# A change to a kernel

A Trainium2 kernel in raw Bass. Each change is traced through the code before it is run; then its result is given, and at the end why.

## The inputs

The reference program's inputs, by name, type and shape:

~~~text
x: float32 [3125, 256]
src: int32 [103125]
dst: int32 [103125]
edge_attr_20: float32 [103125, 20]
edge_weight: float32 [103125]
edge_weight_n2: float32 [103125]
L0_gnn_W: float32 [4, 256, 64]
L0_gnn_att_src: float32 [4, 64]
L0_gnn_att_dst: float32 [4, 64]
L0_gnn_bias: float32 [256]
L1_gnn_Wf1: float32 [20, 256]
L1_gnn_bf1: float32 [256]
L1_gnn_Wf2: float32 [256, 256]
L1_gnn_bf2: float32 [256]
L1_gnn_Wu1: float32 [256, 256]
L1_gnn_bu1: float32 [256]
L1_gnn_Wu2: float32 [256, 256]
L1_gnn_bu2: float32 [256]
L1_gnn_gamma: float32 [256]
L1_gnn_beta: float32 [256]
L2_gnn_gamma: float32 [256]
L2_gnn_beta: float32 [256]
L2_gnn_W_in: float32 [256, 256]
L2_gnn_b_in: float32 [256]
L2_gnn_W_out: float32 [256, 256]
L2_gnn_b_out: float32 [256]
L2_gnn_W_x2i: float32 [512, 512]
L2_gnn_b_x2i: float32 [512]
L2_gnn_W_h2h: float32 [256, 512]
L3_gnn_W_g1: float32 [256, 32]
L3_gnn_as_g1: float32 [32]
L3_gnn_ad_g1: float32 [32]
L3_gnn_b_g1: float32 [32]
L3_gnn_W_g2: float32 [32, 32]
L3_gnn_as_g2: float32 [32]
L3_gnn_ad_g2: float32 [32]
L3_gnn_b_g2: float32 [32]
L3_gnn_W_gf: float32 [32, 32]
L3_gnn_b_gf: float32 [32]
L3_gnn_W_m1: float32 [256, 64]
L3_gnn_b_m1: float32 [64]
L3_gnn_g_m1: float32 [64]
L3_gnn_be_m1: float32 [64]
L3_gnn_W_m2: float32 [64, 64]
L3_gnn_b_m2: float32 [64]
L3_gnn_g_m2: float32 [64]
L3_gnn_be_m2: float32 [64]
L3_gnn_W_m3: float32 [64, 32]
L3_gnn_b_m3: float32 [32]
L3_gnn_g_m3: float32 [32]
L3_gnn_be_m3: float32 [32]
L3_gnn_W_f: float32 [32, 256]
L3_gnn_b_f: float32 [256]
~~~

## The kernel

This version passes the check below. Parts that the changes do not touch are left out, as marked.

~~~python
from contextlib import ExitStack
import concourse.bass as bass
from concourse import mybir
F32 = mybir.dt.float32
BF16 = mybir.dt.bfloat16
I32 = mybir.dt.int32
ALU = mybir.AluOpType
ACT = mybir.ActivationFunctionType
AX = mybir.AxisListType.X
N = 3125
E = 103125
D = 256
P = 125
NT = N // P
EC = E // P
# ... lines 16 to 23 stand in the diff
G3 = 32
HID, LAT = 64, 32
NSL = 5
NNI = NT // NSL
SC = 25
SSL = 3
NSS = EC // SC
EPS = 1e-5
BIG = 1e30
# ... lines 33 to 39 stand in the diff
    peeled = min(turns, 2 if deepest else 1)
    for t in range(peeled):
        for s in range(slots):
            for stage, lag in stages:
# ... lines 44 to 54 left out
def first(it):
    return isinstance(it, int) and it == 0
def gnn_kernel(nc, x, src, dst, edge_attr_20, edge_weight, edge_weight_n2, w, out):
    ctx = ExitStack()
    with ctx:
        def sb(name, shape, dt=F32):
            return ctx.enter_context(nc.sbuf_tensor(name, shape, dt))
# ... lines 62 to 72 left out
        t_g1 = dram("table_gat1", (N, G3 + 1))
        t_g2 = dram("table_gat2", (N, G3 + 1))
# ... lines 75 to 92 left out
        as_e = view(o_r1, LANES, T * HEADS).rearrange("p (t h) -> p t h", h=HEADS)
# ... lines 94 to 99 left out
        keep3 = arena[:, :].rearrange("p (t f) -> p t f", f=G3 + 1)
# ... lines 101 to 115 left out
        def upper(rows, n):
            o_up[0] += n
            assert o_up[0] <= AR
            return view(o_up[0] - n, rows, n)
# ... lines 120 to 126 stand in the diff
        wtmp = upper(LANES, D)
        iota_i = sb("iota_i", [LANES, LANES], I32)
        iota = sb("iota", [LANES, LANES])
        idn = sb("idn", [LANES, LANES])
# ... lines 131 to 137 stand in the diff
        posi = sb("posi", [P, SSL, SC], I32)
        pay = sb("pay", [LANES, SLOTS, TG * S_REC])
        pay_d = pay[:, :, 0:TG * D_REC].rearrange("p s (j c) -> p s j c", c=D_REC)
        pay_s = pay[:, :, :].rearrange("p s (j c) -> p s j c", c=S_REC)
        idxi = sb("idxi", [LANES, SLOTS, TG], I32)
        oh = sb("onehot", [LANES, SLOTS, TG, P])
        ohb = sb("onehot_mask", [LANES, SLOTS, TG, P], BF16)
# ... lines 145 to 147 left out
        hidT = wide[:, :].rearrange("p (s c e) -> p s c e", s=2, c=2)
        stage = wide[0:P, 0:SSL * SC * S_REC].rearrange("p (s e) -> p s e", s=SSL)
        gu = wide[:, 0:NSL * 2 * P].rearrange("p (s c n) -> p s c n", s=NSL, c=2)
# ... lines 151 to 156 stand in the diff
        hg3 = sb("hg3", [LANES, SLOTS, TG, G3 + 1])
        msg3 = sb("msg3", [LANES, 2, TG, G3 + 1])
        acc3 = sb("acc3", [P, NT, G3 + 1])
        tb3 = sb("tb3", [P, NT, G3 + 2])
        den = sb("den", [P, NT, HEADS])
        own = sb("own", [P, NT, HEADS])
# ... lines 163 to 182 left out
        ps = [ctx.enter_context(nc.psum_tensor(f"ps{n}", [128, 512], F32)) for n in range(8)]
        def turned_at(sl, rows=LANES, banks=3):
            return ps[sl % banks][0:rows, 0:2 * P].rearrange("p (c n) -> p c n", c=2)
# ... lines 186 to 189 left out
        PH = [
            dict(kind=MAX, order="d", heads=HEADS, width=HEADS, table=t_as, ring=hg3),
            dict(kind=SUM, order="d", heads=HEADS, width=D, table=t_h, ring=hg, acc=acc0),
# ... lines 193 to 211 stand in the diff
            "score_step": {SUM: 4},
            "exp_ready": {SUM: 1},
            "msg_ready": {SUM: 1, FILT: 2},
            "hidden": {FILT: 1},
            "hidden_act": {FILT: 1},
            "filtered": {FILT: 2},
        }
        esem = {n: sem(n) for n in RATES}
        loaded = [sem(f"loaded{s}") for s in range(SLOTS)]
        gathered = [sem(f"gathered{s}") for s in range(SLOTS)]
# ... lines 222 to 226 left out
        def wait_for(eng, k, name, it, sl, c=0, back=0):
            if sl < back:
                if first(it):
                    return
                it, sl = it - 1, sl + SLOTS
            r = RATES[name][PH[k]["kind"]]
            eng.wait_ge(esem[name], before(k, name) + r * SLOTS * it + r * (sl - back) + (c or r))
        def wait_loaded(eng, k, it, sl):
            eng.wait_ge(loaded[sl], 16 * NI * k + 16 * (it + 1))
        def wait_gathered(eng, k, it, sl):
            eng.wait_ge(gathered[sl], gathers_before(k) + 16 * TG * (it + 1))
        def phase_begins(eng, k):
# ... lines 239 to 249 stand in the diff
        st_ld = [sem(f"st_ld{n}") for n in range(SSL)]
        scat = [sem(f"scat{n}") for n in range(SSL)]
        SCAT1 = 16 * SC * (NSS // SSL)
        NODE = dict(a=(0, 1, 2, 3, 5), t=(0, 2, 3, 4, 5, 8, 9), c=(0, 2, 3, 4, 5, 8, 9), m=(0, 3, 5, 6, 7, 8, 9),
# ... lines 254 to 267 left out
        def nwait(eng, name, it, sl, back=0, c=0):
# ... lines 269 to 280 left out
        once = {kind: sem(kind) for kind in ONCE}
        def wait_once(eng, kind, name):
            eng.wait_ge(once[kind], ONCE[kind].index(name) + 1)
# ... lines 284 to 287 left out
        def flat(ap):
            return ap.rearrange("p a f -> p (a f)")
# ... lines 290 to 336 left out
        def _(sp):
            for to, frm in ((ints, dst), (ints2, src), (ew, edge_weight), (ew2, edge_weight_n2)):
                sp.dma_start(to, frm.rearrange("(p e) -> p e", e=EC)).then_inc(s["in_edges"], 16)
# ... lines 340 to 343 left out
            for to, frm in W_LOADS:
                sp.dma_start(to, frm).then_inc(s["w_small"], 16)
            av = edge_attr_20.rearrange("(p e) c -> p e c", e=EC)
            def attr(it, sl):
                sp.wait_ge(scat[sl], SCAT1 + 16 * SC * it)
                sp.sem_inc(s["sp_go"], 1)
                sp.dma_start(stage[:, sl, :].rearrange("p (e c) -> p e c", c=S_REC)[:, :, 0:RB],
                             av[:, bass.ds(SSL * SC * it + SC * sl, SC), :]).then_inc(st_ld[sl], 16)
# ... lines 352 to 355 left out
            def edge_loads(k):
                ph = PH[k]
                phase_begins(sp, k)
                def load(it, sl):
                    wait_for(sp, k, "onehot", it, sl, back=SLOTS)
                    sp.sem_inc(s["sp_go"], 1)
                    if ph["table"] is not None:
                        wait_for(sp, k, "idx_ready", it, sl, back=SLOTS)
                        sp.sem_inc(s["sp_go"], 1)
                    if ph["kind"] == FILT:
                        wait_for(sp, k, "turned", it, sl, back=SLOTS)
                        sp.sem_inc(s["sp_go"], 1)
                    to, frm = (pay_d, vd) if ph["order"] == "d" else (pay_s, vs)
# ... lines 369 to 373 left out
            sp.dma_start(by_node(t_as), tab[:, :, D:D + HEADS]).then_inc(s["table_ready"], 16)
# ... lines 375 to 390 left out
            sp.wait_ge(esem["acc_done"], before(4, "acc_done"))
            sp.dma_start(by_node(d_aout), r1).then_inc(s["spill"], 16)
            edge_loads(4)
            sp.wait_ge(esem["acc_done"], before(5, "acc_done"))
# ... lines 395 to 407 left out
            sp.dma_start(by_node(t_g1), tb3[:, :, 0:G3 + 1]).then_inc(s["table_ready"], 16)
# ... lines 409 to 413 left out
            sp.dma_start(by_node(t_g2), tb3[:, :, 0:G3 + 1]).then_inc(s["table_ready"], 16)
# ... lines 415 to 425 left out
            sp.wait_ge(esem["acc_done"], before(9, "acc_done"))
# ... lines 427 to 431 left out
        def _(pool):
            nc.gpsimd.memset(fill_s, 0.0)
            nc.gpsimd.memset(fill_d, 0.0).then_inc(s["pool_go"], 1)
            pool.wait_ge(s["pool_go"], 1)
# ... lines 436 to 442 stand in the diff
            pool.wait_ge(s["consts"], 1)
            nc.gpsimd.affine_select(out=idn[:, :], in_=idn[:, :], compare_op=ALU.not_equal, fill=1.0,
                                    base=0, pattern=[[-1, LANES]], channel_multiplier=1).then_inc(s["consts"], 1)
            nc.gpsimd.affine_select(out=utri[:, :], in_=utri[:, :], compare_op=ALU.is_ge, fill=1.0,
                                    base=0, pattern=[[-1, P]], channel_multiplier=1).then_inc(s["consts"], 1)
            def scatter(order, rec, dest):
                n0 = 0 if order == "d" else NSS
# ... lines 450 to 460 left out
            pool.wait_ge(s["blank"], 2 * 16 * (T // FILL))
            scatter("d", D_REC, slots_d)
            scatter("s", S_REC, slots_s)
            def gathers(k):
                ph = PH[k]
                phase_begins(pool, k)
                def step(it, sl):
# ... lines 468 to 477 stand in the diff
                        pool.indirect_dma_start(
                            ph["ring"][:, sl, j, 0:ph["width"]], None, ph["table"],
                            bass.IndirectOffsetOnAxis(ap=idxi[:, sl, j:j + 1], axis=0))\
                            .then_inc(gathered[sl], 16)
                skewed(pool, NI, SLOTS, [(step, 0)])
# ... lines 483 to 496 left out
        def _(act):
            A = nc.scalar.activation
            def stage_copies(order):
                aux, rec, off = (aux_d, D_REC, 0) if order == "d" else (aux_s, S_REC, RB)
                done = 0 if order == "d" else SCAT1
                act.wait_ge(s["sorted_" + order], 1)
                def step(it, sl):
                    if done or not first(it):
                        act.wait_ge(scat[sl], done + 16 * SC * it)
                    span = bass.ds(SSL * SC * it + SC * sl, SC)
                    A(stage[:, sl, 0:SC * rec].rearrange("p (e c) -> p e c", c=rec)[:, :, off:off + 4],
                      aux[:, span, :], ACT.Copy)
                    A(posi[:, sl, :], pos[order][:, span], ACT.Copy).then_inc(s["stage_cp"], 1)
# ... lines 510 to 525 left out
            def own_weight(H, name):
                wait_once(act, "maxima", name)
                A(own[:, :, 0:H], own[:, :, 0:H], ACT.Exp).then_inc(once["own_weight"], 1)
# ... lines 529 to 533 left out
            tiles(act, (to_ring("a0", "t0"), 0), (table0, 3))
            def edges(k):
                ph = PH[k]
                kind, H, width = ph["kind"], ph.get("heads"), ph["width"]
                phase_begins(act, k)
                def indices(it, sl):
# ... lines 540 to 542 left out
                    A(idxi[:, sl, :], pay_d[:, sl, :, D_IDX] if ph["order"] == "d" else pay_s[:, sl, :, S_IDX],
                      ACT.Copy).then_inc(esem["idx_ready"], 1)
                def keep(it, sl):
                    wait_gathered(act, k, it, sl)
                    to = as_e if H == HEADS else keep3
                    A(to[:, bass.ds(TG * SLOTS * it + TG * sl, TG), :], hg3[:, sl, :, 0:width], ACT.Copy)\
                        .then_inc(esem["kept"], 1)
                def turn_copy(it, sl):
                    wait_for(act, k, "turned", it, sl)
                    if kind == SUM:
                        wait_for(act, k, "dst_terms", it, sl, back=2)
                        A(ot[0:P, sl % 2, :, :], ps[4 + sl % 2][0:P, :].rearrange("p (j e) -> p j e", j=TG),
                          ACT.Copy).then_inc(esem["turn_copied"], 1)
                    else:
                        wait_for(act, k, "hidden", it, sl, back=2)
                        A(rT[:, sl % 2, :], ps[4][0:RB + 1, :], ACT.Copy).then_inc(esem["turn_copied"], 1)
                def exps(it, sl):
                    wait_for(act, k, "score_step", it, sl)
                    wait_for(act, k, "scattered", it, sl, back=2)
                    A((msg if H == HEADS else msg3)[:, sl % 2, :, width:width + H], arg[:, sl % 2, :, 0:H],
                      ACT.Exp).then_inc(esem["exp_ready"], 1)
                def silu(it, sl):
                    wait_for(act, k, "hidden", it, sl)
                    wait_for(act, k, "filtered", it, sl, back=2)
# ... lines 567 to 573 stand in the diff
            wait_once(act, "taken", "h0")
            edges(0)
            own_weight(HEADS, "adm0")
            edges(1)
            def h1(it, sl):
                normalised(it, sl, flat(r1[:, bass.ds(tile_no(it, sl), 1), :])).then_inc(nsem("a1"), 1)
# ... lines 580 to 582 left out
            def agg(it, sl):
                nwait(act, "t2", it, sl, back=NSL)
                A(hs[:, sl, :], flat(r0[:, bass.ds(tile_no(it, sl), 1), :]), ACT.Copy).then_inc(nsem("a2"), 1)
# ... lines 586 to 596 left out
            act.wait_ge(esem["acc_done"], before(3, "acc_done"))
# ... lines 598 to 617 left out
            def a_in(it, sl):
                nwait(act, "t4", it, sl, back=NSL)
                A(ai[:, sl, :], flat(r1[:, bass.ds(tile_no(it, sl), 1), :]), ACT.Copy).then_inc(nsem("i4"), 1)
# ... lines 621 to 631 left out
            act.wait_ge(esem["acc_done"], before(5, "acc_done"))
            tiles(act, (a_in, 0), (a_turned, 0), (gates, 1))
            def bias_stage(name, got, to, frm, bias):
                def stage_(it, sl):
                    nwait(act, got, it, sl)
                    A(to[:, rows_of(tile_no(it, sl))], frm(sl), ACT.Identity, bias=bias).then_inc(nsem(name), 1)
                return stage_
            def norm_relu(n, to, rows):
                norm_ready(f"bn{n}", bsc[0:rows, 0:1])
                A(to, to, ACT.Relu, bias=bsh[0:rows, 0:1], scale=bsc[0:rows, 0:1]).then_inc(once["relu"], 1)
# ... lines 642 to 675 left out
        def _(pe):
            MM = nc.tensor.matmul
# ... lines 678 to 695 left out
            def table(name, got, freed_by, wide_w, width):
                def stage_(it, sl):
                    nwait(pe, got, it, sl)
                    nwait(pe, freed_by, it, sl, back=NSL)
                    for c in range(2):
                        last = MM(ps[3 + sl][0:P, 0:width], tT[:, sl, c, :], wide_w[:, c, :],
                                  start=(c == 0), stop=(c == 1))
                    last.then_inc(nsem(name), 1)
                return stage_
# ... lines 705 to 714 stand in the diff
                total = width + (H if kind == SUM else 0)
                phase_begins(pe, k)
# ... lines 717 to 732 stand in the diff
                    for j in range(TG):
                        last = nc.tensor.transpose(ps[4 + sl % 2][0:P, j * LANES:(j + 1) * LANES],
                                                   oh[:, sl, j, :], idn[:, :])
                    last.then_inc(esem["turned"], 1)
# ... lines 737 to 744 stand in the diff
                    last.then_inc(esem["dst_terms"], 1)
                def sums(it, sl):
                    if kind == WSUM:
                        wait_for(pe, k, "onehot", it, sl)
                        wait_gathered(pe, k, it, sl)
# ... lines 750 to 764 stand in the diff
                    for j in range(TG):
                        last = nc.tensor.transpose(ps[4][0:RB + 1, j * LANES:(j + 1) * LANES],
                                                   pay_s[:, sl, j, 0:RB + 1], idn[:, :])
                    last.then_inc(esem["turned"], 1)
                def hidden(it, sl):
                    wait_for(pe, k, "turn_copied", it, sl)
                    wait_for(pe, k, "hidden_act", it, sl, back=1)
                    for c in range(2):
                        last = MM(ps[5 + c][:, :], wf1[:, c * LANES:(c + 1) * LANES], rT[:, sl % 2, :],
                                  start=True, stop=True)
                    last.then_inc(esem["hidden"], 1)
                def filt(it, sl):
                    wait_for(pe, k, "hidden_act", it, sl)
                    for half in range(2):
                        wait_for(pe, k, "msg_ready", it, sl, c=half + 1, back=1)
                        for j in (2 * half, 2 * half + 1):
                            to = ps[2 + half][:, D * (j % 2):D * (j % 2 + 1)]
                            for c in range(2):
                                MM(to, hidT[:, sl % 2, c, j * LANES:(j + 1) * LANES], wf2[:, c, :],
                                   start=(c == 0), stop=False)
                            last = MM(to, ones3[:, :], bf2p[:, :], start=False, stop=True)
                        last.then_inc(esem["filtered"], 1)
# ... lines 787 to 793 stand in the diff
            wait_once(pe, "maxima", "adm0")
            edges(1)
            edges(2)
            def mlp(name, got, freed_by, weight, source, to):
# ... lines 798 to 868 left out
            wait_once(pe, "maxima", "adm5")
# ... lines 870 to 877 left out
            wait_once(pe, "maxima", "adm7")
# ... lines 879 to 884 left out
            def last3(it, sl):
                nwait(pe, "f9", it, sl)
                MM(ps[3 + sl][0:P, 0:D], onT[:, sl, :], wf[:, :], start=True, stop=True).then_inc(nsem("o9"), 1)
            tiles(pe, (turn("t9", "q9", "c9", G3), 0), (latent, 1), (last3, 2))
        @block.vector
        def _(dve):
            V = nc.vector
            links = [0]
            def link(ins):
                links[0] += 1
                ins.then_inc(s["link"], 1)
                dve.wait_ge(s["link"], links[0])
            V.memset(ones3[:, :], 1.0)
            V.memset(wm2[:, HID:], 0.0)
            V.memset(wm3[:, LAT:], 0.0)
            V.memset(wgf[:, LAT:], 0.0)
# ... lines 901 to 908 stand in the diff
            def split(n, high, low):
                link(V.tensor_scalar(ints, n, 1.0 / P, None, ALU.mult))
                link(V.tensor_copy(high, ints))
                for op, add in ((ALU.is_ge, ALU.add), (ALU.is_lt, ALU.subtract)):
                    link(V.scalar_tensor_tensor(low, high, -float(P), n, ALU.mult, ALU.add))
                    link(V.tensor_scalar(adj, low, float(P) if op == ALU.is_ge else 0.0, None, op))
                    link(V.tensor_tensor(high, high, adj, add))
                link(V.scalar_tensor_tensor(low, high, -float(P), n, ALU.mult, ALU.add))
            def at(order_aux, c):
# ... lines 918 to 929 left out
            def chain(ins, per, i, c):
                ins.then_inc(s["sort_step"], 1)
                dve.wait_ge(s["sort_step"], steps[0] + per * i + c)
            def sort(order, n):
                h = hi[order]
                with dve.Fori(0, NT) as b:
                    chain(V.tensor_scalar(mask, h, iota[0:P, bass.ds(b, 1)], None, ALU.is_equal), 2, b, 1)
                    chain(V.tensor_reduce(cnt[:, bass.ds(b, 1)], mask, AX, ALU.add), 2, b, 2)
# ... lines 938 to 953 stand in the diff
                with dve.Fori(0, NT) as b:
                    chain(V.tensor_scalar(mask, h, iota[0:P, bass.ds(b, 1)], None, ALU.is_equal), 3, b, 1)
                    chain(V.tensor_tensor_scan(scan, mask, mask, base[:, bass.ds(b, 1)], ALU.add, ALU.bypass),
                          3, b, 2)
                    dve.sem_inc(s["sort_go"], 1)
                    chain(V.copy_predicated(rank, mask.bitcast(I32), scan), 3, b, 3)
                steps[0] += 3 * NT
                link(V.tensor_scalar(ints, rank, -1.0, None, ALU.add))
# ... lines 962 to 965 left out
                V.scalar_tensor_tensor(pos[order], scan, float(T), rank, ALU.mult, ALU.add)\
                    .then_inc(s["sorted_" + order], 1)
                dve.wait_ge(s["sorted_" + order], 1)
# ... lines 969 to 986 left out
            def layernorm(n):
                with dve.Fori(0, NT) as i:
                    V.bn_stats(flat(lst[:, bass.ds(i, 1), :]), flat(xs[:, bass.ds(i, 1), :])).then_inc(s["ln_stats"], 1)
# ... lines 990 to 997 left out
                V.tensor_scalar(lrstd[:, :], lvar[:, :], EPS, None, ALU.add).then_inc(once["variance"], 1)
# ... lines 999 to 1002 left out
            def turn_copy(name, got, freed_by, rows=LANES, chunks=2, banks=3):
# ... lines 1004 to 1011 left out
            tiles(dve, (turn_copy("c0", "t0", "m0"), 0))
            all_tiles(dve, "o0")
            V.tensor_copy(adm[:, :, 0:HEADS], tab[:, :, D + HEADS:TABW])
            V.tensor_copy(acc0[:, :, 0:D], tab[:, :, 0:D])
# ... lines 1016 to 1024 stand in the diff
                dorder = ph["order"] == "d"
                payload, c_lo, c_w = (pay_d, D_LO, D_W) if dorder else (pay_s, S_LO, S_W)
                phase_begins(dve, k)
# ... lines 1028 to 1077 stand in the diff
                        wait_for(dve, k, "scattered", it, sl, back=2)
                        if H == HEADS:
                            wait_gathered(dve, k, it, sl)
                            for j in range(TG):
                                last = V.tensor_tensor(
                                    msg[:, sl % 2, j, 0:D].rearrange("p (h f) -> p h f", h=H),
                                    hg[:, sl, j, :].rearrange("p (h f) -> p h f", h=H),
                                    msg[:, sl % 2, j, D:D + H].unsqueeze(2).to_broadcast([LANES, H, FH]), ALU.mult)
# ... lines 1086 to 1089 left out
                        last.then_inc(esem["msg_ready"], 1)
                        return
                    wait_gathered(dve, k, it, sl)
                    wait_for(dve, k, "scattered", it, sl, back=2)
                    for half in range(2):
                        wait_for(dve, k, "filtered", it, sl, c=half + 1)
                        V.tensor_tensor(msg[:, sl % 2, 2 * half:2 * half + 2, 0:D],
                                        ps[2 + half][:, :].rearrange("p (j f) -> p j f", j=2),
# ... lines 1098 to 1111 stand in the diff
                m, a, o = adm[:, :, H:2 * H], adm[:, :, 0:H], own[:, :, 0:H]
                V.tensor_tensor(o, o, a, ALU.add)
                link(V.tensor_tensor(m, mx[:, :, 0:H], a, ALU.add))
                V.scalar_tensor_tensor(o, o, SLOPE, o, ALU.mult, ALU.max)
                link(V.scalar_tensor_tensor(m, m, SLOPE, m, ALU.mult, ALU.max))
                V.tensor_tensor(o, o, m, ALU.subtract).then_inc(once["maxima"], 1)
# ... lines 1118 to 1120 left out
            for h in range(HEADS):
                rows = acc0[:, :, h * FH:(h + 1) * FH]
# ... lines 1123 to 1135 left out
            V.tensor_tensor(xs, xs, r1, ALU.add).then_inc(once["taken"], 1)
# ... lines 1137 to 1146 left out
            def batchnorm(n, stats, gamma, beta, rows=LANES, chunks=2):
# ... lines 1148 to 1152 left out
                V.tensor_scalar(sc, mv[0:rows, 0:chunks, 1], EPS, None, ALU.add).then_inc(once["variance"], 1)
# ... lines 1154 to 1157 left out
                V.tensor_tensor(sh, beta, sh, ALU.subtract).then_inc(once["norm"], 1)
            tiles(dve, (turn_copy("c2", "t2", "p2", banks=2), 0), (node_stats("j2", "y2", r1T), 3))
            batchnorm(1, "j2", cols[:, 4:6], cols[:, 6:8])
            def x_add(name, got, at_):
                def stage_(it, sl):
                    nwait(dve, got, it, sl)
                    xt = flat(xs[:, bass.ds(tile_no(it, sl), 1), :])
                    V.tensor_tensor(xt, xt, at_(sl)[0:P, 0:D], ALU.add).then_inc(nsem(name), 1)
# ... lines 1166 to 1177 left out
            def feat_bias(it, sl):
# ... lines 1179 to 1181 left out
                V.tensor_tensor(fio[:, sl, :], ps[3 + sl][0:P, :], bias_io[:, :], ALU.add).then_inc(nsem("f3"), 1)
# ... lines 1183 to 1188 left out
            def blend(it, sl):
# ... lines 1190 to 1193 left out
                for c, (a, b, op) in enumerate(((h_, ng, ALU.subtract), (o, ig, ALU.mult), (o, ng, ALU.add))):
                    if c:
                        nwait(dve, "d4", it, sl, c=c)
                    ins = V.tensor_tensor(o, a, b, op).then_inc(nsem("d4"), 1)
# ... lines 1198 to 1213 left out
            def attention(k, n):
# ... lines 1215 to 1224 left out
                rows = acc3[:, :, 0:G3]
# ... lines 1226 to 1232 left out
            def blend3(it, sl):
# ... lines 1234 to 1238 left out
                V.scalar_tensor_tensor(onT[0:LAT, sl, :], latT[:, rows_of(tile_no(it, sl))], 0.5,
                                       tT[0:LAT, sl, 1, :], ALU.mult, ALU.add).then_inc(nsem("f9"), 1)
            def x_out(it, sl):
                nwait(dve, "w9", it, sl)
                dve.wait_ge(nsem(f"ld9_{sl}"), 16 * (it + 1))
                V.tensor_tensor(r1[:, sl, :], r1[:, sl, :], hs[:, sl, :], ALU.add).then_inc(nsem("y9"), 1)
# ... lines 1245 to 1268 left out
~~~

## The check

Each version is built for the chip and then run in the instruction-level simulator with its race detector on. The run must end, and the outputs must be finite and agree with the reference within bounds. A version can fail by a data race, a semaphore race, a deadlock, NaN or inf, wrong values, a read of memory that it has not written, or a refusal by the build. The simulator fills memory that was never written with NaN and refuses most reads of bytes that still belong to an earlier tile.

## Change 1, to the kernel above

~~~diff
--- before.py
+++ after.py
@@ -16,8 +16,9 @@
 LANES = 128
 TG = 4
 SLOTS = 4
-T = -(-((E + NT * (LANES - 1)) // LANES) // (TG * SLOTS)) * TG * SLOTS
-NG = T // TG
+GE = TG * LANES
+NG = -(-((E + NT * (GE - 1)) // GE) // SLOTS) * SLOTS
+T = NG * TG
 NI = NG // SLOTS
 RB = 20
 HEADS, FH = 4, 64
@@ -33,7 +34,7 @@
 SLOPE = 0.2
 D_IDX, D_LO, D_W, D_REC = 0, 1, 2, 4
 S_ONE, S_IDX, S_LO, S_W, S_REC = RB, RB + 1, RB + 2, RB + 3, RB + 4
-MAX, SUM, FILT, WSUM = "max", "sum", "filter", "weighted sum"
+MAX, MAX1, SUM, FILT, WSUM = "max", "max of one head", "sum", "filter", "weighted sum"
 def skewed(eng, turns, slots, stages):
     deepest = max(lag for _, lag in stages)
     assert deepest < slots
@@ -120,7 +121,7 @@
         FILL = T // 16
         fill_s = upper(LANES, FILL * S_REC).rearrange("p (t c) -> p t c", c=S_REC)
         fill_d = upper(LANES, FILL * D_REC).rearrange("p (t c) -> p t c", c=D_REC)
-        tile_i, tile_f, bsum = upper(1, T).bitcast(I32), upper(1, T), upper(1, T)
+        group_i, group_f, bsum = upper(1, NG).bitcast(I32), upper(1, NG), upper(1, NG)
         ints, ints2 = upper(P, EC).bitcast(I32), upper(P, EC).bitcast(I32)
         att = upper(LANES, 2 * D).rearrange("p (n f) -> p n f", n=2)
         att3 = upper(LANES, 4 * G3).rearrange("p (n f) -> p n f", n=4)
@@ -131,7 +132,7 @@
         idn4 = sb("idn4", [LANES, HEADS, LANES], BF16)
         ones = sb("ones", [LANES, LANES])
         utri = sb("utri", [P, P])
-        bkt = {"d": sb("bucket_d", [1, T], I32), "s": sb("bucket_s", [1, T], I32)}
+        bkt = {"d": sb("bucket_d", [1, NG], I32), "s": sb("bucket_s", [1, NG], I32)}
         cnt, base = sb("cnt", [P, NT]), sb("base", [P, NT])
         tot_i, til_i = sb("tot_i", [LANES, NT], I32), sb("til_i", [LANES, NT], I32)
         til, ends, start = (sb(n, [LANES, NT]) for n in ("til", "ends", "start"))
@@ -151,6 +152,7 @@
         aT = wide[:, 0:4 * P].rearrange("p (c n) -> p c n", c=4)
         gT = wide[:, 4 * P:8 * P].rearrange("p (c n) -> p c n", c=4)
         tm = sb("tm", [P, SLOTS, TG, HEADS])
+        tm2 = sb("tm2", [P, SLOTS, HEADS])
         mx = sb("mx", [P, NT, HEADS])
         adm = sb("adm", [P, NT, 2 * HEADS])
         arg = sb("arg", [LANES, 2, TG, HEADS])
@@ -193,19 +195,19 @@
             dict(kind=FILT, order="s", width=D, table=t_x1, ring=hg, acc=r0),
             dict(kind=WSUM, order="s", width=D, table=t_fo, ring=hg, acc=r1),
             dict(kind=WSUM, order="d", width=D, table=t_fi, ring=hg, acc=r1),
-            dict(kind=MAX, order="d", heads=1, width=G3 + 1, table=t_g1, ring=hg3),
+            dict(kind=MAX1, order="d", heads=1, width=G3 + 1, table=t_g1, ring=hg3),
             dict(kind=SUM, order="d", heads=1, width=G3, table=None, acc=acc3),
-            dict(kind=MAX, order="d", heads=1, width=G3 + 1, table=t_g2, ring=hg3),
+            dict(kind=MAX1, order="d", heads=1, width=G3 + 1, table=t_g2, ring=hg3),
             dict(kind=SUM, order="d", heads=1, width=G3, table=None, acc=acc3),
         ]
-        ALL = (MAX, SUM, FILT, WSUM)
+        ALL = (MAX, MAX1, SUM, FILT, WSUM)
         RATES = {
             "idx_ready": dict.fromkeys(ALL, 1),
             "onehot": dict.fromkeys(ALL, 1),
-            "scattered": dict.fromkeys(ALL, TG),
-            "acc_done": dict.fromkeys(ALL, TG),
-            "reduced": {MAX: TG},
-            "kept": {MAX: 1},
+            "scattered": dict.fromkeys(ALL, 1) | {MAX: TG},
+            "acc_done": dict.fromkeys(ALL, 1),
+            "reduced": {MAX: TG + 1, MAX1: 1},
+            "kept": {MAX: 1, MAX1: 1},
             "turned": {SUM: 1, FILT: 1},
             "turn_copied": {SUM: 1, FILT: 1},
             "dst_terms": {SUM: 1},
@@ -239,11 +241,12 @@
             if k:
                 eng.wait_ge(esem["acc_done"], before(k, "acc_done"))
                 eng.wait_ge(esem["kept"], before(k, "kept"))
-        def sum_at(k, j):
+        def sum_at(k, sl):
             ph = PH[k]
-            if ph["kind"] == FILT:
-                return ps[j // 2][0:P, D * (j % 2):D * (j % 2 + 1)]
-            return ps[j][0:P, 0:ph["width"] + (ph["heads"] if ph["kind"] == SUM else 0)]
+            return ps[sl % (2 if ph["kind"] == FILT else 4)][
+                0:P, 0:ph["width"] + (ph["heads"] if ph["kind"] == SUM else 0)]
+        def sum_banks(k):
+            return 2 if PH[k]["kind"] == FILT else 4
         s = {n: sem(n) for n in """consts consts_v w_small in_edges in_x filled blank w_late ln_stats link sort_step sort_go
              cnt_ready prefix_ready stage_cp sorted_d sorted_s att_ready table_ready table_spare spill lat_in
              pool_go sp_go parts_in""".split()}
@@ -436,7 +439,7 @@
             nc.gpsimd.memset(fill_s[:, :, S_LO], -1.0)
             nc.gpsimd.memset(fill_d[:, :, D_LO], -1.0).then_inc(s["filled"], 1)
             nc.gpsimd.iota(iota_i[:, :], pattern=[[1, LANES]], base=0, channel_multiplier=0)
-            nc.gpsimd.iota(tile_i, pattern=[[1, T]], base=0, channel_multiplier=0)
+            nc.gpsimd.iota(group_i, pattern=[[1, NG]], base=0, channel_multiplier=0)
             nc.gpsimd.memset(idn[:, :], 0.0)
             nc.gpsimd.memset(utri[:, :], 0.0)
             nc.gpsimd.memset(ones[:, :], 1.0).then_inc(s["consts"], 1)
@@ -468,10 +471,10 @@
                     wait_for(pool, k, "idx_ready", it, sl)
                     pool.sem_inc(s["pool_go"], 1)
                     if not first(it):
-                        if ph["kind"] == MAX:
+                        if ph["kind"] in (MAX, MAX1):
                             wait_for(pool, k, "kept", it, sl, back=SLOTS)
                             pool.sem_inc(s["pool_go"], 1)
-                        wait_for(pool, k, "scattered" if ph["kind"] in (MAX, WSUM) else "msg_ready",
+                        wait_for(pool, k, "scattered" if ph["kind"] in (MAX, MAX1, WSUM) else "msg_ready",
                                  it, sl, back=SLOTS)
                         pool.sem_inc(s["pool_go"], 1)
                     for j in range(TG):
@@ -567,7 +570,7 @@
                     A(hidT[:, sl % 2, 0, :], ps[5][:, :], ACT.Silu)
                     A(hidT[:, sl % 2, 1, :], ps[6][:, :], ACT.Silu).then_inc(esem["hidden_act"], 1)
                 stages = [(indices, 0)] if ph["table"] is not None else []
-                stages += {MAX: [(keep, 3)], SUM: [(turn_copy, 0), (exps, 1)],
+                stages += {MAX: [(keep, 3)], MAX1: [(keep, 3)], SUM: [(turn_copy, 0), (exps, 1)],
                            FILT: [(turn_copy, 0), (silu, 1)], WSUM: []}[kind]
                 skewed(act, NI, SLOTS, stages)
             act.wait_ge(s["table_ready"], 32)
@@ -705,10 +708,9 @@
             pe.wait_ge(s["w_small"], 16 * len(W_LOADS))
             pe.wait_ge(s["att_ready"], 1)
             tiles(pe, (turn("t0", "a0", "c0"), 0), (table("m0", "c0", "o0", wx0, TABW), 1))
-            def bucket(k, it, sl, j):
-                at = TG * SLOTS * it + TG * sl + j
-                return pe.value_load(bkt[PH[k]["order"]][0:1, bass.ds(at, 1)] if not isinstance(at, int)
-                                     else bkt[PH[k]["order"]][0:1, at:at + 1], min_val=0, max_val=NT - 1)
+            def bucket(k, it, sl):
+                g = SLOTS * it + sl
+                return pe.value_load(bkt[PH[k]["order"]][0:1, bass.ds(g, 1)], min_val=0, max_val=NT - 1)
             def edges(k):
                 ph = PH[k]
                 kind, H, width = ph["kind"], ph.get("heads"), ph["width"]
@@ -717,16 +719,22 @@
                 def maxima(it, sl):
                     wait_for(pe, k, "onehot", it, sl)
                     wait_gathered(pe, k, it, sl)
-                    a0 = 0 if H == HEADS else G3
+                    if kind == MAX1:
+                        wait_for(pe, k, "reduced", it, sl, back=SLOTS)
                     for j in range(TG):
-                        wait_for(pe, k, "reduced", it, sl, c=j + 1, back=1)
-                        MM(ps[j][0:P, 0:H * LANES], ohb[:, sl, j, :],
+                        if kind == MAX:
+                            wait_for(pe, k, "reduced", it, sl, c=j + 1, back=1)
+                        to = ps[j if kind == MAX else sl][0:P, :]
+                        c0 = 0 if kind == MAX else j * LANES
+                        MM(to[:, c0:c0 + H * LANES], ohb[:, sl, j, :],
                            idn4[:, 0:H, :].rearrange("p h e -> p (h e)"), start=True, stop=False)
                         for h in range(H):
-                            last = MM(ps[j][0:P, h * LANES:(h + 1) * LANES],
-                                      hg3[:, sl, j, a0 + h:a0 + h + 1].to_broadcast([LANES, P]), idn[:, :],
+                            a = width - H + h
+                            last = MM(to[:, c0 + h * LANES:c0 + (h + 1) * LANES],
+                                      hg3[:, sl, j, a:a + 1].to_broadcast([LANES, P]), idn[:, :],
                                       start=False, stop=(h == H - 1))
-                        last.then_inc(esem["scattered"], 1)
+                        if kind == MAX or j == TG - 1:
+                            last.then_inc(esem["scattered"], 1)
                 def turn_onehot(it, sl):
                     wait_for(pe, k, "onehot", it, sl)
                     wait_for(pe, k, "turn_copied", it, sl, back=2)
@@ -737,8 +745,8 @@
                 def dst_terms(it, sl):
                     wait_for(pe, k, "turn_copied", it, sl)
                     wait_for(pe, k, "score_step", it, sl, back=2)
+                    b = bucket(k, it, sl)
                     for j in range(TG):
-                        b = bucket(k, it, sl, j)
                         last = MM(ps[6 + sl % 2][:, 2 * HEADS * j:2 * HEADS * j + 2 * H],
                                   ot[0:P, sl % 2, j, :], flat(adm[:, bass.ds(b, 1), 0:2 * H]),
                                   start=True, stop=True)
@@ -750,15 +758,15 @@
                         rows = hg[:, sl, :, :]
                     else:
                         rows = (msg if total > G3 + 1 else msg3)[:, sl % 2, :, 0:total]
+                    wait_for(pe, k, "acc_done", it, sl, back=sum_banks(k))
+                    if kind == SUM:
+                        wait_for(pe, k, "msg_ready", it, sl)
                     for j in range(TG):
-                        if kind == SUM and j == 0:
-                            wait_for(pe, k, "msg_ready", it, sl)
                         if kind == FILT and j % 2 == 0:
                             wait_for(pe, k, "msg_ready", it, sl, c=j // 2 + 1)
-                        if kind != FILT or j % 2 == 0:
-                            wait_for(pe, k, "acc_done", it, sl, c=j + 1 + (kind == FILT), back=1)
-                        MM(sum_at(k, j), oh[:, sl, j, :], rows[:, j, :], start=True, stop=True)\
-                            .then_inc(esem["scattered"], 1)
+                        last = MM(sum_at(k, sl), oh[:, sl, j, :], rows[:, j, :],
+                                  start=(j == 0), stop=(j == TG - 1))
+                    last.then_inc(esem["scattered"], 1)
                 def turn_attr(it, sl):
                     wait_loaded(pe, k, it, sl)
                     wait_for(pe, k, "turn_copied", it, sl, back=1)
@@ -787,7 +795,7 @@
                 if kind == FILT:
                     pe.wait_ge(s["parts_in"], 48)
                 skewed(pe, NI, SLOTS,
-                       {MAX: [(maxima, 0)], WSUM: [(sums, 0)],
+                       {MAX: [(maxima, 0)], MAX1: [(maxima, 0)], WSUM: [(sums, 0)],
                         SUM: [(turn_onehot, 0), (dst_terms, 1), (sums, 2)],
                         FILT: [(turn_attr, 0), (hidden, 1), (filt, 2), (sums, 3)]}[kind])
             edges(0)
@@ -901,8 +909,9 @@
             V.memset(onT[LAT:LAT + 1, :, :], 1.0)
             dve.wait_ge(s["consts"], 3)
             V.tensor_copy(iota[:, :], iota_i[:, :])
-            V.tensor_copy(tile_f, tile_i)
-            link(V.tensor_copy(idn4[:, :, :], idn[:, :].unsqueeze(1).to_broadcast([LANES, HEADS, LANES])))
+            V.tensor_copy(group_f, group_i)
+            link(V.tensor_scalar(idn4[:, :, :], idn[:, :].unsqueeze(1).to_broadcast([LANES, HEADS, LANES]),
+                                 -BIG, None, ALU.mult))
             dve.wait_ge(s["in_edges"], 64)
             V.tensor_copy(n_d, ints)
             link(V.tensor_copy(n_s, ints2))
@@ -938,16 +947,16 @@
                 steps[0] += 2 * NT
                 dve.sem_inc(s["cnt_ready"], 1)
                 dve.wait_ge(s["prefix_ready"], n)
-                link(V.tensor_scalar(tot_i[:, :], ps[0][:, 64:64 + NT], float(LANES - 1), None, ALU.add))
-                link(V.tensor_scalar(til_i[:, :], tot_i[:, :], 7, None, ALU.logical_shift_right))
+                link(V.tensor_scalar(tot_i[:, :], ps[0][:, 64:64 + NT], float(GE - 1), None, ALU.add))
+                link(V.tensor_scalar(til_i[:, :], tot_i[:, :], GE.bit_length() - 1, None, ALU.logical_shift_right))
                 link(V.tensor_copy(til[:, :], til_i[:, :]))
                 link(V.tensor_tensor_scan(ends[:, :], til[:, :], til[:, :], 0.0, ALU.add, ALU.bypass))
                 link(V.tensor_tensor(start[:, :], ends[:, :], til[:, :], ALU.subtract))
-                link(V.scalar_tensor_tensor(base[:, :], start[0:P, :], float(LANES), ps[0][0:P, 0:NT],
+                link(V.scalar_tensor_tensor(base[:, :], start[0:P, :], float(GE), ps[0][0:P, 0:NT],
                                             ALU.mult, ALU.add))
                 link(V.memset(bsum, 0.0))
                 with dve.Fori(1, NT) as b:
-                    chain(V.scalar_tensor_tensor(bsum, tile_f, start[0:1, bass.ds(b, 1)], bsum,
+                    chain(V.scalar_tensor_tensor(bsum, group_f, start[0:1, bass.ds(b, 1)], bsum,
                                                  ALU.is_ge, ALU.add), 1, b, 0)
                 steps[0] += NT - 1
                 link(V.tensor_copy(bkt[order][:, :], bsum))
@@ -1016,9 +1025,9 @@
             V.tensor_copy(mx[:, :, :], tab[:, :, D:D + HEADS])
             V.tensor_copy(own[:, :, :], tab[:, :, D:D + HEADS]).then_inc(once["taken"], 1)
             wait_once(dve, "taken", "h0")
-            def bucket(k, it, sl, j):
-                at_ = TG * SLOTS * it + TG * sl + j
-                return dve.value_load(bkt[PH[k]["order"]][0:1, bass.ds(at_, 1)], min_val=0, max_val=NT - 1)
+            def bucket(k, it, sl):
+                g = SLOTS * it + sl
+                return dve.value_load(bkt[PH[k]["order"]][0:1, bass.ds(g, 1)], min_val=0, max_val=NT - 1)
             def edges(k):
                 ph = PH[k]
                 kind, H, width = ph["kind"], ph.get("heads"), ph["width"]
@@ -1028,50 +1037,57 @@
                 def onehots(it, sl):
                     wait_loaded(dve, k, it, sl)
                     wait_for(dve, k, "scattered", it, sl, back=SLOTS)
-                    for j in range(TG):
-                        low = payload[:, sl, j, c_lo:c_lo + 1]
-                        if kind == MAX:
-                            last = V.tensor_scalar(ohb[:, sl, j, :], iota[:, 0:P], low, -BIG,
-                                                   ALU.not_equal, ALU.mult)
-                        elif kind == WSUM:
-                            last = V.tensor_scalar(oh[:, sl, j, :], iota[:, 0:P], low,
+                    lows = payload[:, sl, :, c_lo:c_lo + 1].to_broadcast([LANES, TG, P])
+                    nodes = iota[:, 0:P].unsqueeze(1).to_broadcast([LANES, TG, P])
+                    if kind in (MAX, MAX1):
+                        last = V.tensor_tensor(ohb[:, sl, :, :], nodes, lows, ALU.not_equal)
+                    elif kind == WSUM:
+                        for j in range(TG):
+                            last = V.tensor_scalar(oh[:, sl, j, :], iota[:, 0:P], payload[:, sl, j, c_lo:c_lo + 1],
                                                    payload[:, sl, j, c_w:c_w + 1], ALU.is_equal, ALU.mult)
-                        else:
-                            last = V.tensor_scalar(oh[:, sl, j, :], iota[:, 0:P], low, None, ALU.is_equal)
+                    else:
+                        last = V.tensor_tensor(oh[:, sl, :, :], nodes, lows, ALU.is_equal)
                     last.then_inc(esem["onehot"], 1)
                 def maxima(it, sl):
-                    for j in range(TG):
-                        wait_for(dve, k, "scattered", it, sl, c=j + 1)
-                        V.tensor_reduce(tm[:, sl, j, 0:H], ps[j][0:P, 0:H * LANES]
-                                        .rearrange("p (h e) -> p h e", h=H), AX, ALU.max)\
+                    if kind == MAX:
+                        for j in range(TG):
+                            wait_for(dve, k, "scattered", it, sl, c=j + 1)
+                            V.tensor_reduce(tm[:, sl, j, 0:H], ps[j][0:P, 0:H * LANES]
+                                            .rearrange("p (h e) -> p h e", h=H), AX, ALU.max)\
+                                .then_inc(esem["reduced"], 1)
+                        wait_for(dve, k, "reduced", it, sl, c=TG)
+                        V.tensor_reduce(tm2[:, sl, 0:H], tm[:, sl, :, 0:H].rearrange("p j h -> p h j"), AX, ALU.max)\
                             .then_inc(esem["reduced"], 1)
-                    for j in range(TG):
-                        wait_for(dve, k, "reduced", it, sl, c=j + 1)
-                        added_before(it, sl, j)
-                        m = flat(mx[:, bass.ds(bucket(k, it, sl, j), 1), 0:H])
-                        V.tensor_tensor(m, m, tm[:, sl, j, 0:H], ALU.max).then_inc(esem["acc_done"], 1)
-                def added_before(it, sl, j):
-                    if not (first(it) and sl == 0 and j == 0):
-                        if j:
-                            wait_for(dve, k, "acc_done", it, sl, c=j)
-                        else:
-                            wait_for(dve, k, "acc_done", it, sl, back=1)
-                def scores(it, sl):
+                    else:
+                        wait_for(dve, k, "scattered", it, sl)
+                        V.tensor_reduce(tm2[:, sl, 0:1], ps[sl][0:P, :], AX, ALU.max).then_inc(esem["reduced"], 1)
+                    b = bucket(k, it, sl)
+                    wait_for(dve, k, "reduced", it, sl)
+                    wait_for(dve, k, "acc_done", it, sl, back=1)
+                    m = flat(mx[:, bass.ds(b, 1), 0:H])
+                    V.tensor_tensor(m, m, tm2[:, sl, 0:H], ALU.max).then_inc(esem["acc_done"], 1)
+                def terms(sl, which):
+                    t = ps[6 + sl % 2][:, 0:2 * HEADS * TG].rearrange("p (j c) -> p j c", j=TG)
+                    return t[:, :, which * H:(which + 1) * H]
+                def score0(it, sl):
                     wait_for(dve, k, "dst_terms", it, sl)
-                    if H == HEADS:
-                        source = as_e[:, bass.ds(TG * SLOTS * it + TG * sl, TG), :]
-                    else:
-                        source = keep3[:, bass.ds(TG * SLOTS * it + TG * sl, TG), G3:G3 + 1]
-                    terms = ps[6 + sl % 2][:, 0:2 * HEADS * TG].rearrange("p (j c) -> p j c", j=TG)
+                    wait_for(dve, k, "exp_ready", it, sl, back=2)
+                    span = bass.ds(TG * SLOTS * it + TG * sl, TG)
+                    source = as_e[:, span, :] if H == HEADS else keep3[:, span, G3:G3 + 1]
+                    V.tensor_tensor(arg[:, sl % 2, :, 0:H], source, terms(sl, 0), ALU.add)\
+                        .then_inc(esem["score_step"], 1)
+                def score1(it, sl):
                     a = arg[:, sl % 2, :, 0:H]
-                    wait_for(dve, k, "exp_ready", it, sl, back=2)
-                    V.tensor_tensor(a, source, terms[:, :, 0:H], ALU.add).then_inc(esem["score_step"], 1)
                     wait_for(dve, k, "score_step", it, sl, c=1)
                     V.scalar_tensor_tensor(a, a, SLOPE, a, ALU.mult, ALU.max).then_inc(esem["score_step"], 1)
+                def score2(it, sl):
+                    a = arg[:, sl % 2, :, 0:H]
                     wait_for(dve, k, "score_step", it, sl, c=2)
-                    V.tensor_tensor(a, a, terms[:, :, H:2 * H], ALU.min).then_inc(esem["score_step"], 1)
+                    V.tensor_tensor(a, a, terms(sl, 1), ALU.min).then_inc(esem["score_step"], 1)
+                def score3(it, sl):
+                    a = arg[:, sl % 2, :, 0:H]
                     wait_for(dve, k, "score_step", it, sl, c=3)
-                    V.tensor_tensor(a, a, terms[:, :, H:2 * H], ALU.subtract).then_inc(esem["score_step"], 1)
+                    V.tensor_tensor(a, a, terms(sl, 1), ALU.subtract).then_inc(esem["score_step"], 1)
                 def messages(it, sl):
                     if kind == SUM:
                         wait_for(dve, k, "exp_ready", it, sl)
@@ -1098,14 +1114,16 @@
                                         hg[:, sl, 2 * half:2 * half + 2, :], ALU.mult)\
                             .then_inc(esem["msg_ready"], 1)
                 def adds(it, sl):
-                    for j in range(TG):
-                        wait_for(dve, k, "scattered", it, sl, c=j // 2 * 2 + 2 if kind == FILT else j + 1)
-                        added_before(it, sl, j)
-                        a = flat(ph["acc"][:, bass.ds(bucket(k, it, sl, j), 1), :])
-                        V.tensor_tensor(a, a, sum_at(k, j), ALU.add).then_inc(esem["acc_done"], 1)
+                    b = bucket(k, it, sl)
+                    wait_for(dve, k, "scattered", it, sl)
+                    wait_for(dve, k, "acc_done", it, sl, back=1)
+                    a = flat(ph["acc"][:, bass.ds(b, 1), :])
+                    V.tensor_tensor(a, a, sum_at(k, sl), ALU.add).then_inc(esem["acc_done"], 1)
                 skewed(dve, NI, SLOTS,
-                       {MAX: [(onehots, 0), (maxima, 1)], WSUM: [(onehots, 0), (adds, 2)],
-                        SUM: [(onehots, 0), (scores, 1), (messages, 2), (adds, 3)],
+                       {MAX: [(onehots, 0), (maxima, 1)], MAX1: [(onehots, 0), (maxima, 1)],
+                        WSUM: [(onehots, 0), (adds, 2)],
+                        SUM: [(score0, 1), (onehots, 0), (score1, 1), (messages, 2), (score2, 1), (adds, 3),
+                              (score3, 1)],
                         FILT: [(onehots, 0), (messages, 2), (adds, 3)]}[kind])
                 dve.wait_ge(esem["acc_done"], before(k + 1, "acc_done"))
             def bounds(H, name):
~~~

### Trace

1. The hunks, in order.
   - Constants: `GE = 512`, `NG`, `T = NG * TG`. Padding is now per group of four tiles, not per tile.
   - `MAX1` kind added.
   - `group_i, group_f, bsum` have `NG` entries instead of `T`.
   - `bkt` has `NG` entries.
   - New buffer `tm2`.
   - `PH` 6 and 8 become `MAX1`. `RATES` for `scattered`, `acc_done`, `reduced` and `kept` change.
   - `sum_at(k, sl)` gives one bank per group; `sum_banks` is 4, or 2 for FILT.
   - Pool: iota over `NG`, gather waits name `MAX1`.
   - ACT: stage table gains `MAX1`.
   - PE: `bucket` per group, `maxima`, `dst_terms`, `sums`, stage table.
   - DVE: `idn4` holds `-BIG`, prefix sums in groups, `onehots` as one instruction except for WSUM, `maxima`, scores split into four stages, `adds` per group, new stage order.

2. Sizes. E + 25 × 511 = 103125 + 12775 = 115900; divided by 512 gives 226.4, so 227 groups, rounded to a multiple of 4: NG = 228, NI = 57, T = 912. Before, E + 25 × 127 = 106300 gave 831 tiles, rounded to 832. `FILL = 912 // 16 = 57` and `T // FILL = 16`, so the fill blocks still tile T exactly. `as_e` takes 912 × 4 = 3648 columns. `keep3` needs 912 × 33 = 30096 floats. The sizing of the arena (`AR`) and several other buffers is among the lines left out, so no total can be formed; `bkt` shrinks by 2 × (832 − 228) × 4 = 4832 bytes, which offsets part of the growth.

3. Prefix sums. `tot_i` adds 511, and `GE.bit_length() - 1` is 10 − 1 = 9, the right shift for 512. `base` multiplies `start` by 512, and `bsum` compares `group_f` with starts counted in groups. The three agree. `group_f` is written before the `link` that closes with `idn4`. That link waits for the `idn4` instruction, which VectorE runs after the `group_f` copy, so the wait covers `group_f` too before its first reader.

4. MAX phase 0. Is the new rate of 5 for `reduced` met by its waits? For group (0,0) DVE increments it once per j (values 1 to 4) and then once for `tm2` (5). PE waits at group 1, j = 0 for 5 × 0 + 5 × (1 − 1) + 1 = 1, which is the reduce that read `ps[0]`. At slot 0 of turn 1 the target is 5 × 4 × 0 + 5 × 3 + 1 = 16, the first reduce of group 3. `tm2` waits for c = 4, and the final max waits for the full 5. The counts match. `tm2[:, sl]` is rewritten four groups later, after `acc_done` with `back=1` has ordered its reader.

5. Values of the masks. `ohb` is 1 where the node differs, and `idn4` holds −1e30 on the diagonal, so the product puts −1e30 on non-matching entries and 0 on the matching one; the fp32 matmul then adds the score. The values stay those of the old mask. `lows` is `[128, 4, 1]` broadcast to `[128, 4, 125]`, and `nodes` is broadcast over j: shapes agree, and both inputs are SBUF tensors starting at partition 0.

6. MAX1 phases. All four j of a group go into 128-column parts of `ps[sl]`. Each j opens with `start=True`. The Trainium skill states in its PSUM page that such a matmul clears the status bits over the whole bank, but not the data. Part j − 1 is already finished when part j starts, so no later accumulation onto it is lost. The bank is freed by `wait_for(pe, k, "reduced", it, sl, back=SLOTS)`. That suspicion is closed by the order of the loop over j.

7. `sums`. One accumulation of four matmuls goes to `ps[sl % 4]`, with `start` at j = 0 and `stop` at j = 3. `acc_done` with `back=4` at group 4 asks for 4 × 1 + (0 − 4 + 0) + 1 = 1 through the turn shift (it = 0, sl = 4, sl − back = 0), that is, the add of group 0. SUM uses banks 0 to 3 here, 4 and 5 for `turned`, 6 and 7 for `dst_terms`. FILT uses banks 0 and 1 for sums, 2 and 3 for `filt`, 4 for `turned`, 5 and 6 for `hidden`. No bank is shared.

8. SUM stage order, phase 1, the first SUM phase. DVE was `[(onehots, 0), (scores, 1), (messages, 2), (adds, 3)]`; now it is `(score0, 1), (onehots, 0), (score1, 1), ...`. PE is unchanged: `(turn_onehot, 0), (dst_terms, 1), (sums, 2)`. The printed loop `for stage, lag in stages:` issues stages in list order within a slot, and a lag delays a stage by that number of steps. Does `score0` in front of `onehots` still find its input?
   - DVE step 0: `score0` has no group yet; `onehots(0)` issues and raises `onehot` to before + 1.
   - PE step 0: `turn_onehot(0)` waits for that and issues.
   - ACT step 0: `turn_copy(0)` issues.
   - DVE step 1: first comes `score0(0)`, whose first line is `wait_for(dve, k, "dst_terms", it, sl)`, target before + 1.
   - PE step 1: first comes `turn_onehot(1)`, whose first line is `wait_for(pe, k, "onehot", it, sl)`, target before + 2. Only after it comes `dst_terms(0)`, which would raise `dst_terms`.
   - `onehot` reaches before + 2 only by DVE's `onehots(1)`, which stands after `score0(0)` in DVE's stream.

9. Can another instruction break that ring? `dst_terms` is incremented only by `last.then_inc(esem["dst_terms"], 1)` in PE's stage, and `onehot` only by `last.then_inc(esem["onehot"], 1)` in DVE's stage, in the printed code. The waits stand in each engine's own stream, and an engine passes its waits in program order. The Trainium skill's architecture page gives each engine its own instruction stream, synchronised only through semaphores. The reorder window of TensorE pulls weight loads ahead of matmuls and does not carry it past a semaphore wait on `onehot`. So DVE waits for PE's `dst_terms(0)`, which is behind PE's wait for `onehot(1)`, which is behind DVE's wait.

10. Does the reading of lag matter, since lines 44 to 54 are left out? If lag counted whole turns, `score0` of group 0 would precede `onehots` of group 4, while PE would have `turn_onehot` of group 4 before `dst_terms` of group 0: the same ring. The old order escaped because `onehots(1)` stood in front of `scores(0)`.

11. The rest of the SUM order, briefly. `messages(n−2)` needs `exp_ready(n−2)`, which follows `score3(n−2)` issued in step n−1, and `adds(n−3)` needs `scattered(n−3)`, whose messages issued in step n−1. Neither adds another cycle. FILT and WSUM keep `onehots` first.

12. Weighing. The groups, masks, banks and `reduced` counts hold in the printed lines, and the space total stays open. The ring in steps 8 to 10 is certain on every schedule and comes at group 1 of phase 1, before any output can be completed. The forecast is a deadlock between DVE and PE.

Verdict before the run: it deadlocks (chance of passing: 4 in 100).

### Result

The version deadlocked.

~~~text
DeadlockException: Deadlock detected!
simulate(): machine quiescent with 24 timeline(s) still parked — deadlock:
  core 0 I-11867: parked on SemWait { wait: SyncWait { sync_type: semaphore, id: 108, ant_name: Some("dst_terms"), wait_mode: sem_ge_imm, wait_value: Some(1), wait_reg: None }, receive_overhead_ns: 7 }
  core 0 I-2458: parked on SemWait { wait: SyncWait { sync_type: semaphore, id: 100, ant_name: Some("idx_ready"), wait_mode: sem_ge_imm, wait_value: Some(231), wait_reg: None }, receive_overhead_ns: 8 }
  core 0 I-323: parked on SemWait { wait: SyncWait { sync_type: semaphore, id: 101, ant_name: Some("onehot"), wait_mode: sem_ge_reg, wait_value: None, wait_reg: Some("SP_tmp_320") }, receive_overhead_ns: 0 }
  core 0 I-3847: parked on SemWait { wait: SyncWait { sync_type: semaphore, id: 106, ant_name: Some("turned"), wait_mode: sem_ge_imm, wait_value: Some(2), wait_reg: None }, receive_overhead_ns: 8 }
[cut]
~~~

## Why change 1 failed

Another version passed the same check. Against the failing version:

~~~diff
--- before.py
+++ after.py
@@ -796,7 +796,7 @@
                     pe.wait_ge(s["parts_in"], 48)
                 skewed(pe, NI, SLOTS,
                        {MAX: [(maxima, 0)], MAX1: [(maxima, 0)], WSUM: [(sums, 0)],
-                        SUM: [(turn_onehot, 0), (dst_terms, 1), (sums, 2)],
+                        SUM: [(dst_terms, 1), (turn_onehot, 0), (sums, 2)],
                         FILT: [(turn_attr, 0), (hidden, 1), (filt, 2), (sums, 3)]}[kind])
             edges(0)
             wait_once(pe, "maxima", "adm0")
~~~

In a SUM phase the new DVE order puts `(score0, 1)` before `(onehots, 0)`, while PE keeps `(turn_onehot, 0), (dst_terms, 1)`. At the second step of phase 1, DVE stands at `wait_for(dve, k, "dst_terms", it, sl)` for group 0, target 0 + 1 = 1, the parked wait on `dst_terms`. PE reaches `turn_onehot` of group 1 first. It needs `onehot` 228 + 2 = 230, which only the `onehots` behind `score0` raises; `dst_terms` of group 0 is behind that wait. PE's own parked wait is not among the lines kept; the other waits fit. ACT wants `turned` 2 (group 1), and `idx_ready` 231 = 228 + 3 is for group 2, while ACT has issued indices only for groups 0 and 1.

The rule, from code and message: two engines that each wait for the other's post before posting what the other's wait needs never move. The Trainium skill's architecture page gives every engine its own instruction stream, joined only by semaphores, so a chip would hang too.

The repair, `SUM: [(dst_terms, 1), (turn_onehot, 0), (sums, 2)]`, cures it: group 0's terms are issued before PE asks for group 1's one-hot. In the kernel before the change, DVE's `(onehots, 0)` stood before `(scores, 1)`.

The trace in hindsight. The forecast was right. Step 8 decided it, with step 9 showing that no other increment breaks the ring. Two details are wrong, and neither changes the verdict. Step 1's `PH` 6 and 8 are phases 5 and 7 in the count from 0 that the trace and the code (`adm5`, `adm7`) use. Step 2's 227 groups and 831 tiles are 226 and 830 in the code, because `//` rounds down there; the rounded results 228 and 832 stand. The message confirms target 1 on `dst_terms` and stops ACT at `turned` 2, as the ring predicts. Step 8 read the lag as steps although the body of `skewed` is partly left out; step 10 showed the same ring under the other reading. Step 9's remark that TensorE's reordering does not carry past a semaphore wait on `onehot` rests on no page in those words. The space total left open in step 2, and the masks, groups and banks of steps 3 to 7, are settled for the simulator by the passing version, which differs only in PE's stage order.

To carry over. When stages of a software pipeline are reordered on one engine, write out the second step of every engine that exchanges semaphores with it, and check that no engine waits for the new group before issuing what the other needs for the old one while the other waits for just that before it posts the new group.
